# A change to a kernel

A Trainium2 kernel in raw Bass. Each change is traced through the code before it is run; then its result is given, and at the end why.

## The inputs

The reference program's inputs, by name, type and shape:

~~~text
dense_ctx: float32 [1024, 16]
ids: int32 [1024, 32]
tbl_0: float32 [125000, 64]
tbl_1: float32 [125000, 64]
tbl_2: float32 [125000, 64]
tbl_3: float32 [1250, 64]
tbl_4: float32 [1000, 64]
tbl_5: float32 [1000, 64]
tbl_6: float32 [12500, 64]
tbl_7: float32 [12500, 64]
tbl_8: float32 [1000, 64]
tbl_9: float32 [12500, 64]
tbl_10: float32 [1000, 64]
tbl_11: float32 [1250, 64]
tbl_12: float32 [12500, 64]
tbl_13: float32 [1250, 64]
tbl_14: float32 [1000, 64]
tbl_15: float32 [1250, 64]
tbl_16: float32 [1000, 64]
tbl_17: float32 [12500, 64]
tbl_18: float32 [12500, 64]
tbl_19: float32 [12500, 64]
tbl_20: float32 [12500, 64]
tbl_21: float32 [1250, 64]
tbl_22: float32 [1000, 64]
tbl_23: float32 [1000, 64]
tbl_24: float32 [1250, 64]
tbl_25: float32 [1000, 64]
tbl_26: float32 [1250, 64]
tbl_27: float32 [1000, 64]
tbl_28: float32 [1250, 64]
tbl_29: float32 [1250, 64]
tbl_30: float32 [1000, 64]
tbl_31: float32 [1000, 64]
W_top1: float32 [208, 512]
b_top1: float32 [512]
W_top2: float32 [512, 256]
b_top2: float32 [256]
W_top3: float32 [256, 1]
L0_rec_W0: float32 [128, 1024]
L0_rec_b0: float32 [128]
L0_rec_W1: float32 [128, 2048]
L0_rec_b1: float32 [128]
~~~

## The kernel

This version passes the check below.

~~~python
import numpy as np
import concourse.bass as bass
from concourse import mybir
from contextlib import ExitStack
F32 = mybir.dt.float32
F32R = mybir.dt.float32r
I32 = mybir.dt.int32
ALU = mybir.AluOpType
ACT = mybir.ActivationFunctionType
AX = mybir.AxisListType
P = 128
BATCH, FIELDS, DIM, DENSE = 1024, 32, 64, 16
OUT = 128
HID = OUT // 2
QUADS = P // FIELDS
QUAD_ORDER = (0, 2, 1, 3)
ROWS = 16
COLS = ROWS * DIM
BLOCKS = BATCH // ROWS
HALVES = 2
SC = COLS // HALVES
SROWS = ROWS // HALVES
STEPS = BLOCKS * HALVES
LAST = STEPS - 1
BODY = 4
ITERS = STEPS // BODY
LEFT = FIELDS // 2
HBLKS = HID // FIELDS
ROTS = FIELDS // QUADS
LOW = ROTS // 2
GATHERS = FIELDS * ROWS // P
GROUP = P // ROWS
AHEAD = 3
WRITTEN = 16 * 2 * GATHERS
PITCH = BATCH * DIM + 1024
H1, H2 = 512, 256
C1, C2 = H1 // P, H2 // P
MN = BATCH // SC
P1, P2, P3, P4 = (0, 0), (0, LOW), (1, LOW), (1, 0)
def tiles(p, a, b):
    first = p[0] * ROTS + p[1]
    return slice(first + a, first + b)
SPLITS = (tiles(P1, 0, 4), tiles(P2, 0, 4), tiles(P3, 0, 2), tiles(P4, 0, 2))
SIZES = (4, 4, 2, 2)
FIRST = (0, 4, 8, 10)
NSPLIT = sum(SIZES)
WHOLE3, WHOLE4 = tiles(P3, 2, 4), tiles(P4, 2, 4)
def cin_mlp(nc, ids, first_row, tables, dense_t, w0_first, w0_second, w0l_first, w0l_second, w1, b0, b1,
            w_top1, b_top1, w_top2, b_top2, w_top3, y):
    ctx = ExitStack()
    with ctx:
        def sb(name, shape, dt=F32):
            return ctx.enter_context(nc.sbuf_tensor(name, shape, dt))
        def pb(name, shape):
            return ctx.enter_context(nc.psum_tensor(name, shape, F32))
        def sem(name):
            return ctx.enter_context(nc.semaphore(name))
        fields_dram = nc.dram_tensor("fields_dram", (2 * FIELDS, PITCH), F32).ap()
        ids_sb = sb("ids_sb", [P, BLOCKS * GATHERS], I32)
        first_row_sb = sb("first_row_sb", [P, GATHERS], I32)
        idx = [sb(f"idx{b}", [P, GATHERS], I32) for b in range(2)]
        emb = [sb(f"emb{b}", [P, GATHERS, DIM]) for b in range(2)]
        rot_low = [sb(f"rot_low{b}", [P, LOW, SC]) for b in range(4)]
        rot_high = [sb(f"rot_high{b}", [P, LOW, SC]) for b in range(2)]
        xrep = sb("xrep", [P, COLS])
        prod = [sb(f"prod{k}", [P, LOW, SC]) for k in range(4)]
        prod4 = sb("prod4", [P, 2, SC])
        zh = [sb(f"zh{u}", [P, SIZES[u], SC], F32R) for u in range(4)]
        zl = [sb(f"zl{u}", [P, SIZES[u], SC], F32R) for u in range(4)]
        left_x = sb("left_x", [P, SC])
        left_y = sb("left_y", [P, SC])
        left_parts = sb("left_parts", [P, SC], F32R)
        relu0 = sb("relu0", [P, SC])
        relu1 = sb("relu1", [P, SC])
        w0_sb = sb("w0_sb", [P, LOW, OUT])
        w0b_sb = sb("w0b_sb", [P, LOW, OUT])
        w0l_sb = sb("w0l_sb", [P, HALVES, OUT])
        w0lb_sb = sb("w0lb_sb", [P, HALVES, OUT])
        w0l_parts = sb("w0l_parts", [P, HALVES, OUT], F32R)
        w1_sb = sb("w1_sb", [P, HBLKS * ROTS, OUT])
        w1h = sb("w1h", [P, NSPLIT, OUT], F32R)
        w1l = sb("w1l", [P, NSPLIT, OUT], F32R)
        b0_sb = sb("b0_sb", [P, 1])
        b1_sb = sb("b1_sb", [P, 1])
        wt1_sb = sb("wt1_sb", [P, 2, H1])
        bt1_sb = sb("bt1_sb", [P, C1])
        wt2_sb = sb("wt2_sb", [P, C1, H2])
        bt2_sb = sb("bt2_sb", [P, C2])
        wt3_sb = sb("wt3_sb", [P, C2])
        sums0 = sb("sums0", [P, BATCH // 2])
        feat0 = sb("feat0", [P, BATCH])
        feat1 = sb("feat1", [P, BATCH])
        h1_sb = prod
        h2_sb = rot_low[:C2]
        y_sb = xrep
        out0 = pb("out0", [P, SC])
        out1 = pb("out1", [P, SC])
        hrep = [pb(f"hrep{j}", [P, SC]) for j in range(HBLKS)]
        xr = pb("xr", [P, SC])
        lz = pb("lz", [P, SC])
        z4 = pb("z4", [P, 2, SC])
        banks = [t[:, :] for t in (out0, out1, hrep[0], hrep[1], xr, lz)] + [z4[:, 0, :], z4[:, 1, :]]
        ids_loaded = sem("ids_loaded")
        idx_made = sem("idx_made")
        gather_started = sem("gather_started")
        gathered = [sem(f"gathered{b}") for b in range(2)]
        scratch_written = [sem(f"scratch_written{b}") for b in range(2)]
        xrep_loaded = sem("xrep_loaded")
        left_x_loaded = sem("left_x_loaded")
        left_y_loaded = sem("left_y_loaded")
        rot_low_loaded = [sem(f"rot_low_loaded{b}") for b in range(4)]
        rot_high_loaded = [sem(f"rot_high_loaded{b}") for b in range(2)]
        w0_loaded = sem("w0_loaded")
        w1_loaded = sem("w1_loaded")
        bias_loaded = sem("bias_loaded")
        top_loaded = sem("top_loaded")
        w0_folded = sem("w0_folded")
        w0l_rounded = sem("w0l_rounded")
        w0l_split = sem("w0l_split")
        w1_rounded = sem("w1_rounded")
        w1_split = sem("w1_split")
        zeroed = sem("zeroed")
        xr_copied = sem("xr_copied")
        x_made = sem("x_made")
        p1_made = sem("p1_made")
        p2_made = sem("p2_made")
        p3_made = sem("p3_made")
        z4_made = sem("z4_made")
        p4_made = sem("p4_made")
        zh_made = [sem(f"zh_made{u}") for u in range(4)]
        zl_made = [sem(f"zl_made{u}") for u in range(4)]
        split_used = [sem(f"split_used{u}") for u in range(4)]
        whole3_used = sem("whole3_used")
        whole4_used = sem("whole4_used")
        l0_done = sem("l0_done")
        hrep0_made = sem("hrep0_made")
        hrep1_made = sem("hrep1_made")
        relu0_made = sem("relu0_made")
        relu1_made = sem("relu1_made")
        sum0_made = sem("sum0_made")
        sum1_made = sem("sum1_made")
        left_copied = sem("left_copied")
        left_made = sem("left_made")
        left_rounded = sem("left_rounded")
        left_split = sem("left_split")
        feat0_made = sem("feat0_made")
        h1_done = sem("h1_done")
        h1_made = sem("h1_made")
        h2_done = sem("h2_done")
        h2_made = sem("h2_made")
        y_done = sem("y_done")
        y_made = sem("y_made")
        y_stored = sem("y_stored")
        block = ctx.enter_context(nc.Block())
        def known(i):
            return isinstance(i, int)
        def is_past(i, c, m):
            return not known(i) or BODY * i + c > m
        def is_up_to(i, c, m):
            return not known(i) or BODY * i + c <= m
        @block.gpsimd
        def _(pool):
            def number_rows(n, b):
                pool.tensor_tensor(idx[b][:, :], ids_sb[:, bass.ds(n * GATHERS, GATHERS)], first_row_sb[:, :],
                                   ALU.add).then_inc(idx_made, 1)
            def gather(b, g):
                pool.indirect_dma_start(
                    out=emb[b][:, g, :], out_offset=None, in_=tables,
                    in_offset=bass.IndirectOffsetOnAxis(ap=idx[b][:, g:g + 1], axis=0),
                ).then_inc(gathered[b], 16)
            def gathers(i, c):
                n, b = i * 2 + c // 2 + AHEAD, (c // 2 + AHEAD) % 2
                if c % 2 == 0:
                    pool.wait_ge(idx_made, n + 1)
                    pool.sem_inc(gather_started, 1)
                for g in range(c % 2 * 2, c % 2 * 2 + 2):
                    gather(b, g)
            def low_part(m, u, product):
                pool.wait_ge(zh_made[u], m + 1)
                if not known(m) or m > 0:
                    pool.wait_ge(split_used[u], m)
                pool.tensor_tensor(zl[u][:, :, :], product[:, 0:SIZES[u], :], zh[u][:, :, :].bitcast(F32),
                                   ALU.subtract).then_inc(zl_made[u], 1)
            def step(i, c):
                m = i * BODY + c
                if is_up_to(i, c, LAST - 2 * AHEAD):
                    gathers(i, c)
                low_part(m, 0, prod[1])
                low_part(m, 1, prod[2])
                low_part(m, 2, prod[3])
                if c % 2 and is_up_to(i, c, LAST - 2 * AHEAD - 2):
                    n, b = i * 2 + c // 2 + AHEAD + 1, (c // 2 + AHEAD + 1) % 2
                    pool.wait_ge(scratch_written[b], (i + (c // 2 + AHEAD + 1) // 2) * WRITTEN)
                    number_rows(n, b)
            pool.wait_ge(ids_loaded, 32)
            for n in range(AHEAD):
                if n >= 2:
                    pool.wait_ge(scratch_written[n % 2], WRITTEN)
                number_rows(n, n % 2)
                pool.wait_ge(idx_made, n + 1)
                for g in range(GATHERS):
                    gather(n % 2, g)
            pool.wait_ge(scratch_written[AHEAD % 2], AHEAD // 2 * WRITTEN)
            number_rows(AHEAD, AHEAD % 2)
            for c in range(BODY):
                step(0, c)
            with pool.Fori(1, ITERS - 2) as i:
                for c in range(BODY):
                    step(i, c)
            for k in (ITERS - 2, ITERS - 1):
                for c in range(BODY):
                    step(k, c)
        @block.sync
        def _(sp):
            def write_scratch(n, b, nth):
                sp.wait_ge(gathered[b], nth * (16 * GATHERS))
                for g in range(GATHERS):
                    for c in range(2):
                        row = c * FIELDS + g * GROUP
                        sp.dma_start(
                            fields_dram[row:row + GROUP, bass.ds(n * COLS, COLS)].rearrange("f (r d) -> r f d", d=DIM),
                            emb[b][:, g, :]).then_inc(scratch_written[b], 16)
            def load_rotations(m, high, tile, loaded):
                for q in QUAD_ORDER:
                    first = high * LOW * QUADS + q
                    rows = fields_dram[first:first + FIELDS, bass.ds(m * SC, SC)]
                    src = bass.AP(tensor=rows.tensor, offset=rows.offset,
                                  ap=[[PITCH, FIELDS], [QUADS * PITCH, LOW], [1, SC]])
                    sp.dma_start(tile[q * FIELDS:(q + 1) * FIELDS, :, :], src).then_inc(loaded, 16)
            def load_low(m, b):
                load_rotations(m, 0, rot_low[b], rot_low_loaded[b])
            def load_high(m, b):
                load_rotations(m, 1, rot_high[b], rot_high_loaded[b])
            def load_xrep(n):
                for q in QUAD_ORDER:
                    sp.dma_start(xrep[q * FIELDS:(q + 1) * FIELDS, :],
                                 fields_dram[0:FIELDS, bass.ds(n * COLS, COLS)]).then_inc(xrep_loaded, 16)
            def load_left(n, tile, row, loaded):
                for q in QUAD_ORDER:
                    sp.dma_start(tile[q * FIELDS:(q + 1) * FIELDS, :],
                                 fields_dram[row:row + LEFT, bass.ds(n * COLS, COLS)].rearrange(
                                     "i (h c) -> i h c", h=HALVES)).then_inc(loaded, 16)
            def step(i, c):
                m = i * BODY + c
                if c % HALVES and is_up_to(i, c, LAST - 4):
                    n, b = i * 2 + (c + 3) // 2, (c + 3) // 2 % 2
                    sp.wait_ge(scratch_written[b], (i + (c + 3) // 4 + 1) * WRITTEN)
                    sp.wait_ge(xr_copied, m + 3)
                    load_xrep(n)
                    sp.wait_ge(left_copied, n)
                    load_left(n, left_x, 0, left_x_loaded)
                    sp.wait_ge(left_made, n)
                    load_left(n, left_y, LEFT, left_y_loaded)
                if is_up_to(i, c, LAST - 2):
                    sp.wait_ge(p3_made, m + 1)
                    load_high(m + 2, c % 2)
                if is_up_to(i, c, LAST - 4):
                    b = (c // 2) % 2
                    if c % 2 == 0:
                        sp.wait_ge(scratch_written[b], (i + (c // 2 + 2) // 2 + 1) * WRITTEN)
                    sp.wait_ge(p4_made, m + 1)
                    load_low(m + 4, c)
                if c % HALVES and is_up_to(i, c, LAST - 6):
                    n, b = i * 2 + c // 2 + AHEAD, (c // 2 + AHEAD) % 2
                    write_scratch(n, b, i + (c // 2 + AHEAD) // 2 + 1)
            sp.dma_start(ids_sb[:, :], ids).then_inc(ids_loaded, 16)
            sp.dma_start(first_row_sb[:, :], first_row).then_inc(ids_loaded, 16)
            write_scratch(0, 0, 1)
            sp.wait_ge(scratch_written[0], WRITTEN)
            load_xrep(0)
            load_low(0, 0)
            load_left(0, left_x, 0, left_x_loaded)
            load_left(0, left_y, LEFT, left_y_loaded)
            load_low(1, 1)
            load_high(0, 0)
            write_scratch(1, 1, 1)
            load_high(1, 1)
            sp.wait_ge(scratch_written[1], WRITTEN)
            sp.wait_ge(xr_copied, 2)
            load_xrep(1)
            sp.wait_ge(left_copied, 1)
            load_left(1, left_x, 0, left_x_loaded)
            sp.wait_ge(left_made, 1)
            load_left(1, left_y, LEFT, left_y_loaded)
            load_low(2, 2)
            load_low(3, 3)
            write_scratch(2, 0, 2)
            for c in range(BODY):
                step(0, c)
            with sp.Fori(1, ITERS - 2) as i:
                for c in range(BODY):
                    step(i, c)
            for k in (ITERS - 2, ITERS - 1):
                for c in range(BODY):
                    step(k, c)
            sp.wait_ge(y_made, MN)
            sp.dma_start(y.rearrange("b o -> o b"), y_sb[0:1, :]).then_inc(y_stored, 16)
            sp.wait_ge(y_stored, 16)
        @block.scalar
        def _(act):
            def copy_x(m, c):
                if c == 0:
                    act.wait_ge(xrep_loaded, (m // 2 + 1) * (16 * QUADS) if known(m) else m * (8 * QUADS) + 16 * QUADS)
                if is_past(m, 0, 0) if not known(m) else m > 0:
                    act.wait_ge(x_made, m)
                act.activation(xr[:, :], xrep[:, c * SC:(c + 1) * SC], ACT.Copy).then_inc(xr_copied, 1)
            def copy_left(n):
                act.wait_ge(left_x_loaded, (n + 1) * (16 * QUADS))
                if not known(n) or n > 0:
                    act.wait_ge(left_split, n)
                act.activation(lz[:, :], left_x[:, :], ACT.Copy).then_inc(left_copied, 1)
            def round_left(n):
                act.wait_ge(left_made, n + 1)
                if not known(n) or n > 0:
                    act.wait_ge(l0_done, n * 2)
                act.activation(left_parts[:, :], lz[:, :], ACT.Copy).then_inc(left_rounded, 1)
            def round_split(m, u, made, product):
                act.wait_ge(made, m + 1)
                if not known(m) or m > 0:
                    act.wait_ge(split_used[u], m)
                act.activation(zh[u][:, :, :], product, ACT.Copy).then_inc(zh_made[u], 1)
            def finish_l1(m):
                act.wait_ge(split_used[3], m + 1)
                if not known(m) or m > 0:
                    act.wait_ge(sum1_made, m)
                act.activation(relu1[:, :], out1[:, :], ACT.Relu, bias=b1_sb[:, :]).then_inc(relu1_made, 1)
            def replicate_h(m, j, made):
                rows = HID if j == 0 else FIELDS
                for c in range(P // rows):
                    to = slice(c * rows, (c + 1) * rows)
                    h = slice(0, HID) if j == 0 else slice((c + j) % HBLKS * FIELDS, ((c + j) % HBLKS + 1) * FIELDS)
                    op = act.activation(hrep[j][to, :], out0[h, :], ACT.Relu, bias=b0_sb[h, :])
                op.then_inc(made, 1)
            def replicate_h0(m):
                act.wait_ge(l0_done, m + 1)
                if not known(m) or m > 0:
                    act.wait_ge(p2_made, m)
                replicate_h(m, 0, hrep0_made)
            def replicate_h1(m):
                if not known(m) or m > 0:
                    act.wait_ge(p4_made, m)
                replicate_h(m, 1, hrep1_made)
            def finish_l0(m, b, pair):
                if b == 0 and (not known(pair) or pair > 0):
                    act.wait_ge(sum0_made, pair)
                act.activation(relu0[b * HID:(b + 1) * HID, :], out0[HID:P, :], ACT.Relu,
                               bias=b0_sb[HID:P, :]).then_inc(relu0_made, 1)
            def step(i, c):
                m = i * BODY + c
                b = c % HALVES
                if is_up_to(i, c, LAST - 2):
                    copy_x(m + 2, b)
                if b == 0 and is_up_to(i, c, LAST - 2):
                    copy_left(i * 2 + (c + 2) // 2)
                if b == 1 and is_up_to(i, c, LAST - 1):
                    round_left(i * 2 + (c + 1) // 2)
                round_split(m, 0, p1_made, prod[1][:, :, :])
                if is_past(i, c, 0):
                    finish_l1(m - 1)
                round_split(m, 1, p2_made, prod[2][:, :, :])
                round_split(m, 2, p3_made, prod[3][:, 0:SIZES[2], :])
                if is_up_to(i, c, LAST - 1):
                    replicate_h0(m + 1)
                    finish_l0(m + 1, 1 - b, i * 2 + (c + 1) // 2)
                round_split(m, 3, z4_made, z4[:, :, :])
                if is_up_to(i, c, LAST - 1):
                    replicate_h1(m + 1)
            act.dma_start(w0_sb[:, :, :], w0_first).then_inc(w0_loaded, 16)
            act.dma_start(w0b_sb[:, :, :], w0_second).then_inc(w0_loaded, 16)
            act.dma_start(w0l_sb[:, :, :], w0l_first).then_inc(w0_loaded, 16)
            act.dma_start(w0lb_sb[:, :, :], w0l_second).then_inc(w0_loaded, 16)
            act.dma_start(b0_sb[:, :], b0).then_inc(bias_loaded, 16)
            act.dma_start(b1_sb[:, :], b1).then_inc(bias_loaded, 16)
            act.dma_start(w1_sb[:, :, :], w1).then_inc(w1_loaded, 16)
            act.wait_ge(w0_folded, 4)
            act.activation(w0l_parts[:, :, :], w0l_sb[:, :, :], ACT.Copy).then_inc(w0l_rounded, 1)
            act.wait_ge(w1_loaded, 16)
            for u in range(4):
                act.activation(w1h[:, FIRST[u]:FIRST[u] + SIZES[u], :], w1_sb[:, SPLITS[u], :],
                               ACT.Copy).then_inc(w1_rounded, 1)
            act.wait_ge(bias_loaded, 32)
            copy_x(0, 0)
            copy_left(0)
            copy_x(1, 1)
            round_left(0)
            replicate_h0(0)
            finish_l0(0, 0, 0)
            replicate_h1(0)
            for c in range(BODY):
                step(0, c)
            act.wait_ge(zeroed, 1)
            act.dma_start(feat0[0:DENSE, :], dense_t).then_inc(top_loaded, 16)
            act.dma_start(wt1_sb[:, :, :], w_top1).then_inc(top_loaded, 16)
            act.dma_start(bt1_sb[:, :], b_top1).then_inc(top_loaded, 16)
            act.dma_start(wt2_sb[:, :, :], w_top2).then_inc(top_loaded, 16)
            act.dma_start(bt2_sb[:, :], b_top2).then_inc(top_loaded, 16)
            act.dma_start(wt3_sb[:, :], w_top3).then_inc(top_loaded, 16)
            with act.Fori(1, ITERS - 1) as i:
                for c in range(BODY):
                    step(i, c)
            for c in range(BODY):
                step(ITERS - 1, c)
            act.wait_ge(sum0_made, BLOCKS)
            to = feat0[HID:P, :].rearrange("p (m b r) -> p b m r", b=HALVES, r=SROWS)
            for b in range(HALVES):
                act.activation(to[:, b], sums0[b * HID:(b + 1) * HID, :].rearrange("p (m r) -> p m r", r=SROWS),
                               ACT.Copy).then_inc(feat0_made, 1)
            finish_l1(LAST)
            act.wait_ge(top_loaded, 96)
            for j in range(C1 * MN):
                c, half = j // MN, j % MN
                act.wait_ge(h1_done, j + 1)
                act.activation(h1_sb[c][:, half, :], banks[j], ACT.Relu, bias=bt1_sb[:, c:c + 1]).then_inc(h1_made, 1)
            for j in range(C2 * MN):
                c, half = j // MN, j % MN
                act.wait_ge(h2_done, j + 1)
                act.activation(h2_sb[c][:, half, :], banks[j], ACT.Relu, bias=bt2_sb[:, c:c + 1]).then_inc(h2_made, 1)
            for half in range(MN):
                act.wait_ge(y_done, half + 1)
                act.activation(y_sb[0:1, half * SC:(half + 1) * SC], banks[C2 * MN + half][0:1, :],
                               ACT.Copy).then_inc(y_made, 1)
        @block.vector
        def _(dve):
            def repeated(ap, times):
                return ap[:, :].unsqueeze(1).broadcast_to([P, times, SC])
            def products_l0(m, c, nth):
                dve.wait_ge(xr_copied, m + 1)
                dve.wait_ge(rot_low_loaded[c], nth * (16 * QUADS))
                if not known(m) or m > 0:
                    dve.wait_ge(l0_done, m)
                nc.vector.tensor_tensor(prod[0][:, :, :], repeated(xr, LOW), rot_low[c][:, :, :],
                                        ALU.mult).then_inc(x_made, 1)
            def left_products(n):
                dve.wait_ge(left_copied, n + 1)
                dve.wait_ge(left_y_loaded, (n + 1) * (16 * QUADS))
                nc.vector.tensor_tensor(lz[:, :], lz[:, :], left_y[:, :], ALU.mult).then_inc(left_made, 1)
            def left_low(n):
                dve.wait_ge(left_rounded, n + 1)
                nc.vector.tensor_tensor(left_parts[HID:P, :], lz[HID:P, :], left_parts[HID:P, :].bitcast(F32),
                                        ALU.subtract).then_inc(left_split, 1)
            def low_part4(m):
                dve.wait_ge(zh_made[3], m + 1)
                if not known(m) or m > 0:
                    dve.wait_ge(split_used[3], m)
                nc.vector.tensor_tensor(zl[3][:, :, :], z4[:, :, :], zh[3][:, :, :].bitcast(F32),
                                        ALU.subtract).then_inc(zl_made[3], 1)
            def sum_l0(pair):
                dve.wait_ge(relu0_made, (pair + 1) * 2)
                nc.vector.tensor_reduce(sums0[:, bass.ds(pair * SROWS, SROWS)],
                                        relu0[:, :].rearrange("p (r d) -> p r d", d=DIM),
                                        AX.X, ALU.add).then_inc(sum0_made, 1)
            def sum_l1(m):
                dve.wait_ge(relu1_made, m + 1)
                nc.vector.tensor_reduce(feat1[:, bass.ds(m * SROWS, SROWS)],
                                        relu1[:, :].rearrange("p (r d) -> p r d", d=DIM),
                                        AX.X, ALU.add).then_inc(sum1_made, 1)
            def step(i, c):
                m = i * BODY + c
                b = c % HALVES
                later = not known(m) or m > 0
                low = rot_low[c]
                high = rot_high[b]
                if is_up_to(i, c, LAST - 1):
                    products_l0(m + 1, (c + 1) % 4, i + (c + 1) // 4 + 1)
                if b == 1 and is_up_to(i, c, LAST - 1):
                    left_products(i * 2 + (c + 1) // 2)
                if later:
                    low_part4(m - 1)
                dve.wait_ge(hrep0_made, m + 1)
                if later:
                    dve.wait_ge(zl_made[0], m)
                nc.vector.tensor_tensor(prod[1][:, :, :], repeated(hrep[0], LOW), low[:, :, :],
                                        ALU.mult).then_inc(p1_made, 1)
                if b == 1:
                    if is_up_to(i, c, LAST - 1):
                        left_low(i * 2 + (c + 1) // 2)
                    sum_l0(i * 2 + c // 2)
                dve.wait_ge(rot_high_loaded[b], (i * 2 + c // 2 + 1) * (16 * QUADS))
                if later:
                    dve.wait_ge(zl_made[1], m)
                nc.vector.tensor_tensor(prod[2][:, :, :], repeated(hrep[0], LOW), high[:, :, :],
                                        ALU.mult).then_inc(p2_made, 1)
                dve.wait_ge(hrep1_made, m + 1)
                if later:
                    dve.wait_ge(zl_made[2], m)
                    dve.wait_ge(whole3_used, m)
                nc.vector.tensor_tensor(prod[3][:, :, :], repeated(hrep[1], LOW), high[:, :, :],
                                        ALU.mult).then_inc(p3_made, 1)
                if later:
                    dve.wait_ge(zl_made[3], m)
                nc.vector.tensor_tensor(z4[:, :, :], repeated(hrep[1], 2), low[:, 0:2, :], ALU.mult).then_inc(z4_made, 1)
                if later:
                    dve.wait_ge(whole4_used, m)
                nc.vector.tensor_tensor(prod4[:, :, :], repeated(hrep[1], 2), low[:, 2:4, :],
                                        ALU.mult).then_inc(p4_made, 1)
                if later:
                    sum_l1(m - 1)
            nc.vector.memset(feat0[:, :], 0.0).then_inc(zeroed, 1)
            dve.wait_ge(w0_loaded, 64)
            for rows, k in ((slice(FIELDS, HID), slice(0, 1)), (slice(HID, P), slice(0, 1)), (slice(0, P), slice(1, LOW))):
                nc.vector.tensor_tensor(w0_sb[rows, k, :], w0_sb[rows, k, :], w0b_sb[rows, k, :],
                                        ALU.add).then_inc(w0_folded, 1)
            nc.vector.tensor_tensor(w0l_sb[:, :, :], w0l_sb[:, :, :], w0lb_sb[:, :, :], ALU.add).then_inc(w0_folded, 1)
            dve.wait_ge(w0l_rounded, 1)
            for q in (1, 3):
                rows = slice(q * FIELDS, (q + 1) * FIELDS)
                nc.vector.tensor_tensor(w0l_parts[rows, :, :], w0l_sb[rows, :, :],
                                        w0l_parts[rows, :, :].bitcast(F32), ALU.subtract).then_inc(w0l_split, 1)
            for u in range(4):
                part = slice(FIRST[u], FIRST[u] + SIZES[u])
                dve.wait_ge(w1_rounded, u + 1)
                nc.vector.tensor_tensor(w1l[:, part, :], w1_sb[:, SPLITS[u], :], w1h[:, part, :].bitcast(F32),
                                        ALU.subtract).then_inc(w1_split, 1)
            products_l0(0, 0, 1)
            left_products(0)
            left_low(0)
            for c in range(BODY):
                step(0, c)
            with dve.Fori(1, ITERS - 1) as i:
                for c in range(BODY):
                    step(i, c)
            for c in range(BODY):
                step(ITERS - 1, c)
            low_part4(LAST)
            sum_l1(LAST)
        @block.tensor
        def _(pe):
            def matmuls_l0(m, half, n):
                pe.wait_ge(x_made, m + 1)
                if not known(m) or m > 0:
                    pe.wait_ge(hrep1_made, m)
                    pe.wait_ge(relu0_made, m)
                for t in range(LOW):
                    nc.tensor.matmul(out0[:, :], w0_sb[:, t, :], prod[0][:, t, :], start=t == 0, stop=False)
                pe.wait_ge(left_split, n + 1)
                nc.tensor.matmul(out0[:, :], w0l_parts[:, half, :], left_parts[:, :],
                                 start=False, stop=True).then_inc(l0_done, 1)
            def whole(tiles, product, used, start):
                for t in range(2):
                    mm = nc.tensor.matmul(out1[:, :], w1_sb[:, tiles.start + t, :], product[:, t, :],
                                          start=start and t == 0, stop=False)
                mm.then_inc(used, 1)
            def split(m, u, stop):
                pe.wait_ge(zl_made[u], m + 1)
                for t in range(SIZES[u]):
                    k = FIRST[u] + t
                    for part, (w, z) in enumerate(((w1h, zh[u]), (w1l, zh[u]), (w1h, zl[u]))):
                        mm = nc.tensor.matmul(out1[:, :], w[:, k, :], z[:, t, :], start=False,
                                              stop=stop and t == SIZES[u] - 1 and part == 2)
                mm.then_inc(split_used[u], 1)
            def step(i, c):
                m = i * BODY + c
                if is_past(i, c, 0):
                    split(m - 1, 1, False)
                    split(m - 1, 2, False)
                    split(m - 1, 3, True)
                if is_up_to(i, c, LAST - 1):
                    matmuls_l0(m + 1, (c + 1) % HALVES, i * 2 + (c + 1) // 2)
                pe.wait_ge(p3_made, m + 1)
                if is_past(i, c, 0):
                    pe.wait_ge(relu1_made, m)
                whole(WHOLE3, prod[3][:, 2:4, :], whole3_used, True)
                pe.wait_ge(p4_made, m + 1)
                whole(WHOLE4, prod4, whole4_used, False)
                split(m, 0, False)
            pe.wait_ge(w0_folded, 4)
            pe.wait_ge(w0l_split, 2)
            matmuls_l0(0, 0, 0)
            pe.wait_ge(w1_split, 4)
            for c in range(BODY):
                step(0, c)
            with pe.Fori(1, ITERS - 1) as i:
                for c in range(BODY):
                    step(i, c)
            for c in range(BODY):
                step(ITERS - 1, c)
            split(LAST, 1, False)
            split(LAST, 2, False)
            split(LAST, 3, True)
            pe.wait_ge(top_loaded, 96)
            pe.wait_ge(feat0_made, 2)
            pe.wait_ge(sum1_made, STEPS)
            for c in range(C1):
                for half in range(MN):
                    cols = slice(half * SC, (half + 1) * SC)
                    for k, feat in enumerate((feat0, feat1)):
                        mm = nc.tensor.matmul(banks[c * MN + half], wt1_sb[:, k, c * P:(c + 1) * P], feat[:, cols],
                                              start=k == 0, stop=k == 1)
                    mm.then_inc(h1_done, 1)
            pe.wait_ge(h1_made, C1 * MN)
            for c in range(C2):
                for half in range(MN):
                    for k in range(C1):
                        mm = nc.tensor.matmul(banks[c * MN + half], wt2_sb[:, k, c * P:(c + 1) * P],
                                              h1_sb[k][:, half, :], start=k == 0, stop=k == C1 - 1)
                    mm.then_inc(h2_done, 1)
            pe.wait_ge(h2_made, C2 * MN)
            for half in range(MN):
                for k in range(C2):
                    mm = nc.tensor.matmul(banks[C2 * MN + half][0:1, :], wt3_sb[:, k:k + 1], h2_sb[k][:, half, :],
                                          start=k == 0, stop=k == C2 - 1)
                mm.then_inc(y_done, 1)
def lay_out(inputs):
    a = {name: np.asarray(v) for name, v in inputs.items()}
    i = np.arange(FIELDS)
    w0 = a["L0_rec_W0"].reshape(OUT, FIELDS, FIELDS)
    w1 = a["L0_rec_W1"].reshape(OUT, HID, FIELDS)
    first = np.stack([w0[:, i, (i + r) % FIELDS].T for r in range(LEFT + 1)])
    second = np.stack([w0[:, (i + r) % FIELDS, i].T for r in range(LEFT + 1)])
    w1r = np.stack([np.stack([w1[:, j * FIELDS + i, (i + r) % FIELDS].T for j in range(HBLKS)])
                    for r in range(FIELDS)])
    w1r = w1r.reshape(ROTS, QUADS, HBLKS, FIELDS, OUT)
    w1q = np.stack([np.stack([w1r[:, q, (q + j) % HBLKS] for j in range(HBLKS)])
                    for q in range(QUADS)])
    full = lambda w: w[:LEFT].reshape(LOW, P, OUT).transpose(1, 0, 2)
    def left(w):
        t = np.zeros((QUADS, LEFT, HALVES, HALVES, OUT), w.dtype)
        for half in range(HALVES):
            t[:, :, half, half, :] = w[LEFT, :LEFT]
        return t.reshape(P, HALVES, OUT)
    stacked = [a[f"tbl_{f}"] for f in range(FIELDS)]
    first_row = np.array([sum(t.shape[0] for t in stacked[:f]) for f in range(FIELDS)], np.int32)
    top1 = a["W_top1"]
    pad = np.zeros((HID - DENSE, H1), top1.dtype)
    tile0 = np.concatenate([top1[HID + OUT:], pad, top1[:HID]])
    return {
        "ids": a["ids"].reshape(BLOCKS, ROWS, GATHERS, GROUP).transpose(1, 3, 0, 2).reshape(P, BLOCKS * GATHERS),
        "first_row": np.tile(first_row.reshape(GATHERS, GROUP).T, (ROWS, 1)),
        "dense_t": a["dense_ctx"].T,
        "w0_first": full(first), "w0_second": full(second),
        "w0l_first": left(first), "w0l_second": left(second),
        "w1": w1q.transpose(0, 3, 1, 2, 4).reshape(P, HBLKS * ROTS, OUT),
        "b0": a["L0_rec_b0"].reshape(P, 1), "b1": a["L0_rec_b1"].reshape(P, 1),
        "w_top1": np.stack([tile0, top1[HID:HID + OUT]], axis=1),
        "b_top1": a["b_top1"].reshape(C1, P).T,
        "w_top2": a["W_top2"].reshape(C1, P, H2).transpose(1, 0, 2),
        "b_top2": a["b_top2"].reshape(C2, P).T,
        "w_top3": a["W_top3"].reshape(C2, P).T,
        "tables": np.concatenate(stacked),
    }
def kernel(**inputs):
    import concourse.bacc as bacc
    from concourse.bass_utils import run_bass_kernel_spmd
    nc = bacc.Bacc("TRN2", target_bir_lowering=False, num_devices=1)
    arrays, aps = {}, {}
    for name, a in lay_out(inputs).items():
        a = np.ascontiguousarray(a)
        arrays[f"in_{name}"] = a
        aps[name] = nc.dram_tensor(f"in_{name}", a.shape, mybir.dt.from_np(a.dtype), kind="ExternalInput").ap()
    y = nc.dram_tensor("out_y", (BATCH, 1), F32, kind="ExternalOutput").ap()
    cin_mlp(nc, y=y, **aps)
    r = run_bass_kernel_spmd(nc, [arrays], core_ids=[0])
    return r.results[0]["out_y"]
~~~

## The check

Each version is built for the chip and then run in the instruction-level simulator with its race detector on. The run must end, and the outputs must be finite and agree with the reference within bounds. A version can fail by a data race, a semaphore race, a deadlock, NaN or inf, wrong values, a read of memory that it has not written, or a refusal by the build. The simulator fills memory that was never written with NaN and refuses most reads of bytes that still belong to an earlier tile.

## Change 1, to the kernel above

~~~diff
--- before.py
+++ after.py
@@ -185,13 +185,13 @@
                 m = i * BODY + c
                 if is_up_to(i, c, LAST - 2 * AHEAD):
                     gathers(i, c)
-                low_part(m, 0, prod[1])
-                low_part(m, 1, prod[2])
-                low_part(m, 2, prod[3])
                 if c % 2 and is_up_to(i, c, LAST - 2 * AHEAD - 2):
                     n, b = i * 2 + c // 2 + AHEAD + 1, (c // 2 + AHEAD + 1) % 2
                     pool.wait_ge(scratch_written[b], (i + (c // 2 + AHEAD + 1) // 2) * WRITTEN)
                     number_rows(n, b)
+                low_part(m, 0, prod[1])
+                low_part(m, 1, prod[2])
+                low_part(m, 2, prod[3])
             pool.wait_ge(ids_loaded, 32)
             for n in range(AHEAD):
                 if n >= 2:
@@ -210,16 +210,18 @@
             for k in (ITERS - 2, ITERS - 1):
                 for c in range(BODY):
                     step(k, c)
+        def write_copy(queue, n, b, g, c):
+            row = c * FIELDS + g * GROUP
+            queue.dma_start(
+                fields_dram[row:row + GROUP, bass.ds(n * COLS, COLS)].rearrange("f (r d) -> r f d", d=DIM),
+                emb[b][:, g, :]).then_inc(scratch_written[b], 16)
         @block.sync
         def _(sp):
             def write_scratch(n, b, nth):
                 sp.wait_ge(gathered[b], nth * (16 * GATHERS))
                 for g in range(GATHERS):
                     for c in range(2):
-                        row = c * FIELDS + g * GROUP
-                        sp.dma_start(
-                            fields_dram[row:row + GROUP, bass.ds(n * COLS, COLS)].rearrange("f (r d) -> r f d", d=DIM),
-                            emb[b][:, g, :]).then_inc(scratch_written[b], 16)
+                        write_copy(sp, n, b, g, c)
             def load_rotations(m, high, tile, loaded):
                 for q in QUAD_ORDER:
                     first = high * LOW * QUADS + q
@@ -265,24 +267,25 @@
                     write_scratch(n, b, i + (c // 2 + AHEAD) // 2 + 1)
             sp.dma_start(ids_sb[:, :], ids).then_inc(ids_loaded, 16)
             sp.dma_start(first_row_sb[:, :], first_row).then_inc(ids_loaded, 16)
-            write_scratch(0, 0, 1)
+            sp.wait_ge(gathered[0], 16 * GATHERS)
+            for g in range(GATHERS):
+                write_copy(sp, 0, 0, g, 0)
             sp.wait_ge(scratch_written[0], WRITTEN)
+            load_low(0, 0)
             load_xrep(0)
-            load_low(0, 0)
             load_left(0, left_x, 0, left_x_loaded)
             load_left(0, left_y, LEFT, left_y_loaded)
             load_low(1, 1)
             load_high(0, 0)
-            write_scratch(1, 1, 1)
-            load_high(1, 1)
             sp.wait_ge(scratch_written[1], WRITTEN)
             sp.wait_ge(xr_copied, 2)
             load_xrep(1)
+            load_low(2, 2)
+            load_high(1, 1)
             sp.wait_ge(left_copied, 1)
             load_left(1, left_x, 0, left_x_loaded)
             sp.wait_ge(left_made, 1)
             load_left(1, left_y, LEFT, left_y_loaded)
-            load_low(2, 2)
             load_low(3, 3)
             write_scratch(2, 0, 2)
             for c in range(BODY):
@@ -379,6 +382,13 @@
                 act.activation(w1h[:, FIRST[u]:FIRST[u] + SIZES[u], :], w1_sb[:, SPLITS[u], :],
                                ACT.Copy).then_inc(w1_rounded, 1)
             act.wait_ge(bias_loaded, 32)
+            act.wait_ge(gathered[0], 16 * GATHERS)
+            for g in range(GATHERS):
+                write_copy(act, 0, 0, g, 1)
+            act.wait_ge(gathered[1], 16 * GATHERS)
+            for g in range(GATHERS):
+                for c in range(2):
+                    write_copy(act, 1, 1, g, c)
             copy_x(0, 0)
             copy_left(0)
             copy_x(1, 1)
~~~

### Trace

**Step 1. The diff, hunk by hunk.**
- Pool `step`: the block that waits on `scratch_written[b]` and calls `number_rows` moves ahead of the three `low_part` calls. Touches `idx[b]`, `ids_sb`, `first_row_sb`, `idx_made`, `scratch_written`.
- New `write_copy(queue, n, b, g, c)`, outside any engine body. SP's `write_scratch` calls it.
- SP prologue: block 0 writes only its `c = 0` copies, and block 1's writes leave SP. `load_low(0, 0)` precedes `load_xrep(0)`. `load_high(1, 1)` and `load_low(2, 2)` follow `load_xrep(1)`, ahead of the second left loads.
- ACT prologue: waits on `gathered[0]` and `gathered[1]`, four copies of block 0 (`c = 1`), eight of block 1, all before `copy_x(0, 0)`.

**Step 2. Pool reorder: can the earlier wait starve the work it depends on?** At step m = 4i+c the wait is `scratch_written[b] >= (i + (c // 2 + AHEAD + 1) // 2) * WRITTEN`. For c = 1, b = 0 and the factor is i+2, so block 2i+2 must be written. For c = 3, b = 1 and the factor is again i+2, so block 2i+3.

SP writes `n = i * 2 + c // 2 + AHEAD` at its odd steps: block 2i+3 in step 4i+1 and block 2i+4 in step 4i+3. Both cases have a lead of two steps; take Pool at 4i+3 waiting for SP step 4i+1. That step needs `p4_made >= 4i+2`, which is DVE step 4i+1. DVE there asks for `zl_made[0..2] >= 4i+1`, i.e. `low_part` of step 4i; Pool has already finished 4i+2.

Other SP waits at 4i+1:
- `xr_copied >= 4i+4` needs `copy_x(4i+3)`, in ACT step 4i+1, after `x_made >= 4i+3`. DVE makes that at the head of step 4i+1, after `l0_done >= 4i+2` from PE step 4i.
- `left_copied >= 2i+2` comes from ACT step 4i, and `left_made >= 2i+2` from DVE step 4i+1.
- The `split_used` and `zl_made` that ACT and PE on these paths ask for are of step 4i or earlier.

None needs `low_part(4i+3)`.

**Step 3. The same with numbers.** i = 0, c = 1: block 2 at 2·128 = 256, written by `write_scratch(2, 0, 2)` in the SP prologue, which needs nothing of Pool's steps. i = 0, c = 3: block 3, SP step 1; its gathers are Pool steps 0 and 1. Middle, i = 10, c = 3: block 23, SP step 41, needing `p4_made >= 42`, hence `low_part(40)`, with Pool at 43. For c = 1 at i = 10, block 22 comes from SP step 39, `p4_made >= 40`, hence `low_part(38)`, with Pool at 41. Last: `is_up_to(..., LAST - 8)` gives m <= 119, i = 29, c = 3, n = 63, waiting for block 61 from SP step 117. No cycle.

**Step 4. Can `number_rows` now overwrite `idx[b]` too early?** The write to `idx[b]` for n replaces the rows of n−2. Block n−2's scratch writes were issued only after `gathered[b]` counted its four gathers, and Pool waits for those writes to complete. The gather's read of `idx[b]` is therefore finished. In the same step the gathers use the other parity: at c = 1 they are block 2i+3 on `idx[1]`, while `number_rows` writes `idx[0]`. The gather of n still waits for `idx_made >= n + 1`. The order of `idx_made` increments is unchanged.

**Step 5. Block 0 over two queues: does 128 still mean every copy?** WRITTEN = 16·2·4 = 128. SP issues four copies (64) and ACT four (64), all on `scratch_written[0]`. Each DMA adds 16 in total, and 128 needs all eight complete. The Trainium skill warns, on its DMA page, that two DMAs sharing a semaphore make intermediate counts meaningless; here the wait is for the whole total. A later increment could fill the count only if block 2's writes started early, and SP issues those after its own `sp.wait_ge(scratch_written[0], WRITTEN)`. The wait stays unambiguous.

Destinations: `row = c * FIELDS + g * GROUP` gives SP rows 0 to 31 and ACT rows 32 to 63, disjoint. Both only read `emb[0]`.

**Step 6. Block 1 on ACT.** `act.wait_ge(gathered[1], 16 * GATHERS)` is 64, exactly four gathers. Block 3's gathers reuse `emb[1]` and `gathered[1]`. Pool first passes `scratch_written[AHEAD % 2]` at `AHEAD // 2 * WRITTEN` = 128, so ACT's eight reads are complete. For `emb[0]`, block 2's gathers follow Pool's wait on `scratch_written[0]` at 128, which includes ACT's four. SP's later increments to `scratch_written[1]`, for block 3, follow SP's wait at 128. SP has dropped its wait for `gathered[1] >= 64`, but no SP instruction reads block 1's `emb[1]` now.

**Step 7. Does ACT block something it waits for?** Before `copy_x(0, 0)` ACT needs gathers 0 and 1. Pool's n = 0 and n = 1 need only `ids_loaded >= 32`, whose two loads SP issues first. Pool stops at n = 2 for `scratch_written[0]`, which SP and ACT can supply. DVE's wait on `w1_rounded` is served by ACT instructions before the new block. Then `copy_x(0, 0)` needs `xrep_loaded >= 64` from SP, which SP issues after 128. This closes.

**Step 8. SP's prologue order.** `load_low(0, 0)` and `load_xrep(0)` have separate semaphores and tiles, both after block 0 is complete. `xr_copied >= 2` needs `copy_x(1, 1)`, which needs `x_made >= 1`, which needs `rot_low_loaded[0] >= 64`; that load is already issued. `load_high(1, 1)` now follows this wait: it reads columns 512 to 1023 of block 0 into unused `rot_high[1]`. Its first reader is DVE step 1, and nothing before the wait needs it. `load_low(2, 2)` reads columns 1024 to 1535, block 1, after `scratch_written[1]` reached 128; `rot_low[2]` is fresh. `load_low(3, 3)` is also after that wait. `left_copied >= 1` and `left_made >= 1` depend on first left loads already issued. DVE's `left_low(0)` needs `round_left(0)`, which ACT reaches after `copy_x(1, 1)`.

**Step 9. Legality.** ACT already issues DMAs here, and the skill lists plain DMAs as fit for SP or ACT. The access patterns are the ones SP used, with no cast. `write_copy` closes over names defined earlier, and its integer `bass.ds` start is constant from ACT.

**Step 10. Weighing.** No fault was found. The riskiest new access is ACT's set of scratch writes, read by SP's loads from another queue. The closing lines are SP's waits for `WRITTEN` on `scratch_written[0]` and `scratch_written[1]`, each the sum of every copy. The earlier Pool wait is the next risk, closed by the two-step lead of SP's writes. The forecast is that the version passes.

Verdict before the run: it passes the check (chance of passing: 90 in 100).

### Result

The version passed the check. It also gave the right result on a Trainium2 chip.

## Why change 1 passed

A near version read memory that it had not written, or went out of bounds:

~~~text
RuntimeError: Attempt to read data for sbuf tensor zl2 (id: 30) accessed memory that's uninitialized
~~~

From that version to this one (the hunks that bear on the fault; 4 others are left out):

~~~diff
--- before.py
+++ after.py
@@ -186,13 +186,11 @@
                 if is_up_to(i, c, LAST - 2 * AHEAD):
                     gathers(i, c)
-                low_part(m, 0, prod[1])
-                low_part(m, 1, prod[2])
-                pool.wait_ge(zh_made[2], m + 1)
-                pool.sem_inc(gather_started, 1)
-                pool.dma_start(zl[2][:, :, :].bitcast(F32), prod[3][:, 0:2, :], accum_op=ALU.add).then_inc(zl_made[2], 16)
                 if c % 2 and is_up_to(i, c, LAST - 2 * AHEAD - 2):
                     n, b = i * 2 + c // 2 + AHEAD + 1, (c // 2 + AHEAD + 1) % 2
                     pool.wait_ge(scratch_written[b], (i + (c // 2 + AHEAD + 1) // 2) * WRITTEN)
                     number_rows(n, b)
+                low_part(m, 0, prod[1])
+                low_part(m, 1, prod[2])
+                low_part(m, 2, prod[3])
             pool.wait_ge(ids_loaded, 32)
             for n in range(AHEAD):
~~~

The easiest place to break was the split of block 0's scratch writes. SP issues four copies and ACT four, all adding to `scratch_written[0]`. `sp.wait_ge(scratch_written[0], WRITTEN)` asks for 128, which is 8 × 16, so no count short of all eight copies passes. SP issues block 2's writes only after that wait. Block 1's eight copies on ACT meet `sp.wait_ge(scratch_written[1], WRITTEN)` in the same way.

The moved Pool wait holds because SP's write at step 4i+1 needs `low_part` only up to step 4i, while Pool waits at 4i+3.

The near version fails elsewhere, in the Pool step. It replaces `low_part(m, 2, prod[3])` by a DMA into `zl[2]` with `accum_op=ALU.add`. The DMA page of the Trainium skill says an accumulate reads its destination, and no printed line writes `zl[2]` beforehand. The message names `zl2`. Here `low_part` uses `tensor_tensor` with `prod[3]` and `zh[2]` as inputs and `zl[2]` only as output, so the first access to `zl[2]` is a write. The deciding rule, that an accumulate needs a written destination, rests on that skill page and the message.

The trace in hindsight. Steps 2 and 3 decided the Pool reorder: the last trip, m = 119 with n = 63, waits for block 61 from SP step 117. Steps 5 and 6 decided the split writes, with 64 + 64 = 128 for block 0. Step 2 leaves out SP's own wait on `gathered[1]` in `write_scratch`, but Pool issues block 2i+3's gathers in steps 4i and 4i+1, before its wait at 4i+3, so the conclusion stands. The trace does not examine the first access to `zl[2]`; the moved `low_part` makes it a plain write. The simulator run settles the absence of a race or deadlock there, and the separate chip run gave the right result.

To carry over. When one buffer's DMA writes are divided between two queues on one semaphore, check that the wait equals the sum of all their increments and that no later write can add early. When an accumulating DMA replaces a plain write, check who wrote its destination first.
